# A change to a kernel

A Trainium2 kernel in raw Bass. Each change is traced through the code before it is run; then its result is given, and at the end why.

## The inputs

From the reference program:

~~~python
kernel_name = 'mk_adaln_d2_jaxref_r4_6a6db6'
~~~

The reference program's inputs, by name, type and shape:

~~~text
L0_attn_x: float32 [4, 1024, 256]
L0_attn_Wk: float32 [4, 128, 256]
L0_attn_Wq: float32 [4, 128, 256]
L0_attn_Wv: float32 [4, 128, 256]
L0_attn_W_out: float32 [256, 512]
L0_attn_b_out: float32 [256]
L0_ffn_weight: float32 [256, 256]
L0_ffn_bias: float32 [256]
L0_c: float32 [4, 256]
L0_wmod: float32 [256, 1536]
L1_attn_in_proj_w: float32 [256, 1024]
L1_attn_conv_w: float32 [512, 1, 4]
L1_attn_conv_b: float32 [512]
L1_attn_x_proj_w: float32 [512, 33]
L1_attn_dt_proj_w: float32 [1, 512]
L1_attn_dt_proj_b: float32 [512]
L1_attn_A_log: float32 [512, 16]
L1_attn_D_param: float32 [512]
L1_attn_c_proj_w: float32 [512, 256]
L1_ffn_wf: float32 [256, 256]
L1_ffn_uf: float32 [256, 256]
L1_ffn_bf: float32 [256]
L1_ffn_wi: float32 [256, 256]
L1_ffn_ui: float32 [256, 256]
L1_ffn_bi: float32 [256]
L1_ffn_wc: float32 [256, 256]
L1_ffn_uc: float32 [256, 256]
L1_ffn_bc: float32 [256]
L1_ffn_wo: float32 [256, 256]
L1_ffn_uo: float32 [256, 256]
L1_ffn_bo: float32 [256]
L1_ffn_in_c: float32 [256]
L1_c: float32 [4, 256]
L1_wmod: float32 [256, 1536]
~~~

## The kernel

This version passes the check below. Parts that the changes do not touch are left out, as marked.

~~~python
from collections import namedtuple
from contextlib import ExitStack
import concourse.bass as bass
from concourse import mybir
F32 = mybir.dt.float32
BF16 = mybir.dt.bfloat16
I32 = mybir.dt.int32
ALU = mybir.AluOpType
ACT = mybir.ActivationFunctionType
AX = mybir.AxisListType
P = 128
B, T, E = 4, 1024, 256
KE = E // P
# ... lines 14 to 18 left out
DI, NS = 512, 16
KD = DI // P
# ... lines 21 to 27 left out
G, TH, JH = 2 * B, 512, 4
STEPS = 2 * NS
LEAD = 5.25
FIRST, LAST = -STEPS - 8, STEPS * G + STEPS + 4
ATTEND, CHANNELS, CONVOLVE, PROJECT = -30, -20, -16, -12
TIMES = {
# ... lines 34 to 36 left out
    "pe_before": {"hn1_t0": -2.25, "hn1_t1": -2.25, "q0": -2, "k0": -2, "s0": 2, "q1": 2, "k1": 3.75, "v0": 5.25,
        "s1": 6, "att0": 7, "v1": 7, "att1": 10.25, "op0": 11, "op1": 11, "xd_t0": 20, "xd_t1": 20,
        "ffn": (20.5, 20.5), "hn3_t": (24, 24), "xb": (24.5, 24.5, 26.5, 26.5), "x_proj": 29},
    "pe_second": {"hn1_t0": 2.25, "hn1_t1": 2.25, "q0": 3, "k0": 3, "s0": 3, "q1": 3, "k1": 7.25, "v0": 8.25,
# ... lines 41 to 45 left out
    "act_before": {"hn1": (-3.5, -3.5), "hB1": (-2.25, -2.25), "q0": 0, "k0": 0, "q1": 3.25, "exp0a": 4.25,
# ... lines 47 to 49 left out
        "x_proj": 28.75, "first_decay": (35, 37.75), "softplus": (33.75, 34.25), "dt_copy": 37.75, "xc_silu": 28.5},
    "act_second": {"hn1": (-10.5, -10.5), "hB1": (6, 6), "q0": 6.25, "k0": 6.25, "q1": 7, "exp0a": 7,
# ... lines 52 to 54 left out
        "softplus": (33.75, 33.75), "dt_copy": 41.25, "xc_silu": 28.5},
# ... lines 56 to 77 left out
BLOCK_STEPS = NS // 2
LONG, LEAST = 1e25, 1e-20
RING = 4
Y, X0, X1, Y0 = 4, 5, 6, 7
FIRST_CONV = (X0, X1, Y0, 2)
OUT_ORDER = (3, 0, 1, 2)
LAST_CPROJ, LAST_GATE, LAST_PX, LAST_OM = (Y0, X0), (X1, 0, 1, 2, 3, Y), (Y0, Y), 0
# ... lines 85 to 88 left out
START = ["consts", "ident", "mask_step", "silu_c", "modcol_mm", "modcol", "modT", "modrow_mm", "modrow",
         "modrow_step", "masks_bf", "wq_step", "wq_mm", "ffnT", "negA", "c0", "halved", "dt_mm",
         "sp_first", "first_dt", "first_row", "sums_open", "wo_gated", "ffn_gated", "cp_gated"]
# ... lines 92 to 94 left out
MAMBA = ["pad", "xb_mm", "xc_init", "conv", "xc", "z_mm", "z_tanh", "z_ev", "bc_mm", "bc_sb", "softplus", "spare",
         "dt_copy", "u", "dt_cut", "first_decay", "to_add"]
SCAN = ["decay", "carry", "inp_part", "inp", "scan", "prod", "dx", "y", "gated"]
RECURRENT = ["cp_mm", "cp_tmp", "resA", "g_mm", "g_ev", "g_sig", "px_mm", "px", "c_f", "i_g", "c_new"]
END = ["om", "om_bias", "fin_add", "fin_tanh", "fin_gate_pool", "fin_gate_dve", "fin_sum", "out"]
LN = namedtuple("LN", "stats aggr step nb hn mm out")
SITES = ("ln1", "ln2", "ln3", "ln4")
def in_time(chains, scan_part, first, last):
    due = [next(c, None) for c in chains]
    for quarter in range(4 * first, 4 * last):
        for i, c in enumerate(chains):
            while due[i] is not None and due[i] <= quarter / 4:
                due[i] = next(c, None)
        scan_part(quarter // 4, quarter % 4)
def build(nc, d):
    with ExitStack() as ctx:
        def sb(name, shape, dt=F32):
            return ctx.enter_context(nc.sbuf_tensor(name, shape, dt))
        names = LOADS + STORES + START + ATTENTION + MAMBA + SCAN + RECURRENT + END
        S = namedtuple("S", names)(*[ctx.enter_context(nc.semaphore(n)) for n in names])
        ln = {site: LN(*[ctx.enter_context(nc.semaphore(site + "_" + n)) for n in LN._fields]) for site in SITES}
        brow_in = [ctx.enter_context(nc.semaphore(f"brow_in{i}")) for i in range(3)]
        crow_in = [ctx.enter_context(nc.semaphore(f"crow_in{i}")) for i in range(3)]
        fin_in = [ctx.enter_context(nc.semaphore(f"fin_in{i}")) for i in range(2)]
        pe, act, dve, pool, sp = nc.tensor, nc.scalar, nc.vector, nc.gpsimd, nc.sync
        ps = ctx.enter_context(nc.psum_tensor("ps", [P, 8, HALF], F32))
# ... lines 121 to 126 left out
        xpw = sb("xpw", [P, KD, 2 * NS + 1])
        cpw = sb("cpw", [P, KD, E])
# ... lines 129 to 131 left out
        negA = sb("negA", [P, KD, NS])
        bias_rows = sb("bias_rows", [P, 3, E])
        identF = sb("identF", [P, P])
# ... lines 135 to 163 left out
        def per_block(a, n):
            return a[:, 0:n].unsqueeze(2).broadcast_to([P, n, BLOCK])
# ... lines 166 to 169 left out
        K = [carve(JH * E) for _ in range(4)]
        qT, hn2 = K[0].rearrange("p (a t) -> p a t", a=2), rows_view(K[0])
        kT, scr, hn3 = K[1].rearrange("p (a t) -> p a t", a=2), K[1], rows_view(K[1])
        hn1, vs, xd = rows_view(K[2]), K[2].rearrange("p (a g v) -> p a g v", a=2, v=P), rows_view(K[2])
# ... lines 174 to 185 left out
        xb_flat = carve(KD * (TH + TAPS))
        xb = xb_flat.rearrange("p (k t) -> p k t", k=KD)
        xc_flat = carve((KD + 1) * TH)
        xc = cols_view(xc_flat)
        start_at = used[0]
        dt_flat, u_flat, sz_flat = carve(KD * TH), carve(KD * TH), carve(KD * TH)
        dt, u, sz = cols_view(dt_flat), cols_view(u_flat), cols_view(sz_flat)
        y2T = sz
        dtx = carve(TH)
        bc_sb = dtx[0:2 * NS + 1, :]
        inp_flat = carve(RING * 2 * TH)
        inp = inp_flat.rearrange("p (r q t) -> p r q t", r=RING, q=2)
        b_at, c_at = (carve(3 * 2 * TH).rearrange("p (r q t) -> p r q t", r=3, q=2) for _ in range(2))
        carried_flat = carve(KD * NS)
        first_decay = amax
        carried = carried_flat.rearrange("p (m i) -> p m i", i=2)
        wm = arena[:, start_at:start_at + 3 * KD * TH].rearrange("p (l k c) -> p l k c", l=2, k=KE)
# ... lines 203 to 209 stand in the diff
        xrs = [[wv_rows] + [rows_view(a) for a in (att_flat, hB1_flat)] + [xrows[(G - 2) % 3]],
               [rows_view(a) for a in (xb_flat[:, 0:JH * E], xb_flat[:, JH * E:2 * JH * E])] + [woT[:], xrows[(G - 1) % 3]]]
        gates1 = rowmod
        mod_d = nc.dram_tensor("mod_scratch", (B, 6, E), F32).ap()
        ffn_d = nc.dram_tensor("ffn_scratch", (P, KE, E), F32).ap()
        px_d = nc.dram_tensor("px_scratch", (G, TH, E), F32).ap()
        xr_d = nc.dram_tensor("xr_scratch", (G, TH, E), F32).ap()
        bc_d = nc.dram_tensor("bc_scratch", (G, 2 * NS + 1, TH), F32).ap()
        def two(a, q):
            return a[:, 2 * q:2 * q + 2, :]
        def two_rows(bank):
            return ps[:, bank, :].rearrange("p (j e) -> p j e", j=2)
        def last_tanh(b):
            return ps[:, LAST_TANH[b]:LAST_TANH[b] + 2, :].rearrange("p q (j e) -> p (q j) e", j=2)
        def vec(name, i=0):
            return vecs[:, VEC[name] + i:VEC[name] + i + 1]
        def before(h):
            return STEPS * (h - 1) - LEAD
        def after(g):
            return STEPS * (g + 1)
        def at_step(m):
            return m // STEPS, m % STEPS // BLOCK_STEPS, m % BLOCK_STEPS
        def states_of(m):
            return ps[:, 2 * (m % 2):2 * (m % 2) + 2, :]
        def xc_of(h, kd):
            return xc[:, kd + (h % 2 if kd == KD - 1 else 0), :]
        def xc_pair(h, p):
            return xc[:, 2:4 + h % 2:1 + h % 2, :] if p else xc[:, 0:2, :]
# ... lines 238 to 249 left out
        def sp_first():
# ... lines 251 to 263 left out
            sp.dma_start(bias_rows[:], d["bias_rows"].rearrange("(o a) e -> o a e", o=1).broadcast_to([P, 3, E])).then_inc(S.attn_in, 16)
# ... lines 265 to 267 left out
            sp.dma_start(xpw[:], d["xpw"]).then_inc(S.ssm_in, 16)
# ... lines 269 to 271 left out
            sp.dma_start(rowmod[:], mod_d[0:1, 0:4, :].broadcast_to([P, 4, E])).then_inc(S.rowmod_in, 16)
# ... lines 273 to 282 left out
            sp.dma_start(rowmod1[:], mod_d[0:1, 4:5, :].broadcast_to([P, 1, E])).then_inc(S.gate1_in, 16)
            yield PROJECT
            sp.wait_ge(S.bc_sb, 1)
            sp.dma_start(bc_d[0], bc_sb).then_inc(S.bc_out, 16)
        def sp_before(h):
# ... lines 288 to 293 left out
            if h >= 3:
                sp.wait_ge(S.xr_out, 16 * (h - 2))
                sp.wait_ge(ln["ln4"].hn, 2 * (h - 2))
            sp.dma_start(xrows[h % 3], half_rows(h)).then_inc(S.xrow_in, 16)
            if h % 2 == 0:
                sp.wait_ge(S.xbias, 2 * h)
                sp.wait_ge(S.res1, 2 * h)
                sp.dma_start(rowmod[:], mod_d[h // 2:h // 2 + 1, 0:4, :].broadcast_to([P, 4, E])).then_inc(S.rowmod_in, 16)
# ... lines 302 to 305 left out
            sp.wait_ge(S.bc_sb, h + 1)
            sp.dma_start(bc_d[h], bc_sb).then_inc(S.bc_out, 16)
            yield t + T["dt_in"]
            sp.wait_ge(S.bc_out, 16 * (h + 1))
            sp.dma_start(dtx, bc_d[h, 2 * NS:2 * NS + 1, :].broadcast_to([P, TH])).then_inc(S.dtx_in, 16)
        def sp_after(g):
# ... lines 312 to 316 left out
            if g % 2:
# ... lines 318 to 320 left out
                sp.dma_start(rowmod1[:], mod_d[b:b + 1, 4:5, :].broadcast_to([P, 1, E])).then_inc(S.gate1_in, 16)
# ... lines 322 to 324 left out
                sp.dma_start(px_d[g].rearrange("(p j) e -> p j e", j=JH), px).then_inc(S.px_out, 16)
        def sp_out(hf, b):
            sp.dma_start(d["out"][b, TH * hf:TH * (hf + 1), :].rearrange("(p j) e -> p j e", j=JH),
                         xrs[hf][b]).then_inc(S.out, 16)
        def sp_final():
            yield after(G - 2) + 31
            for n, b in enumerate(OUT_ORDER):
                sp.wait_ge(S.fin_sum, n + 1)
                sp_out(0, b)
            sp.wait_ge(S.fin_gate_pool, B + 2)
            sp_out(1, 0)
            for n, b in enumerate((1, 2)):
                sp.wait_ge(S.fin_sum, B + n + 1)
                sp_out(1, b)
            for q in range(2):
                sp.wait_ge(S.fin_sum, B + 3 + q)
                sp.dma_start(d["out"][B - 1, TH:T, :].rearrange("(p j) e -> p j e", j=JH)[:, 2 * q:2 * q + 2, :],
# ... lines 342 to 348 stand in the diff
                sp.dma_start(c_at[:, m % 3, :, :], bc_d[h:h + 1, NS + 2 * i:NS + 2 * i + 2, :].broadcast_to([P, 2, TH])).then_inc(crow_in[m % 3], 16)
            m = step + 4
            if quarter == 0 and 0 <= m < G * STEPS:
                h, kd, i = at_step(m)
                if m % STEPS == 0:
                    sp.wait_ge(S.bc_out, 16 * (h + 1))
# ... lines 355 to 362 stand in the diff
            chains = [sp_first()] + [sp_after(g) for g in range(G - 1)] + [sp_before(h) for h in range(1, G)]
            in_time(chains + [sp_final()], sp_scan, FIRST, LAST)
            sp.wait_ge(S.out, 16 * (2 * B + 1))
        def pe_transposes(src, k, bank, done):
            for j in range(JH):
                x = pe.transpose(ps[:, bank, j * P:(j + 1) * P], src[:, j, k * P:(k + 1) * P], identF[:])
            x.then_inc(done, 1)
        def pe_modulation_columns(vectors, bank):
            for v in vectors:
                l, s, c = COLVECS[v]
                for w, idx in enumerate((s, c)):
                    for kk in range(KE):
                        col = (v * 2 + w) * KE + kk
                        for k in range(KE):
                            x = pe.matmul(ps[:, bank, col * B:(col + 1) * B],
                                          wm[:, l, k, idx * E + kk * P:idx * E + (kk + 1) * P], cTin[:, l, k, :],
                                          start=(k == 0), stop=(k == KE - 1))
# ... lines 380 to 386 left out
        def pe_idle(n):
            for _ in range(n):
                pe.matmul(ps[:, 3, :], identF[:], wqT[:, 0:2, :, :].rearrange("p h k v -> p (h k v)"), start=True, stop=True,
                          skip_group_check=True)
        def pe_first():
# ... lines 392 to 396 left out
            pe.wait_ge(ln["ln1"].hn, 2)
            pe_transposes(hn1, 0, X0, ln["ln1"].mm)
            pe_transposes(hn1, 1, X1, ln["ln1"].mm)
            pe.wait_ge(S.wq_in, 16)
            pe.wait_ge(ln["ln1"].out, 2)
# ... lines 402 to 405 left out
            pe_heads(wkT, 0, X1, S.k_mm)
# ... lines 407 to 414 left out
            pe_values(0, Y0)
# ... lines 416 to 418 left out
            pe_values(1, X1)
# ... lines 420 to 428 left out
            pe_op(0, 1, X1)
# ... lines 430 to 432 left out
            for k in range(KE):
                for jo in range(2):
                    x = pe.transpose(ps[:, Y0, (k * 2 + jo) * P:(k * 2 + jo + 1) * P],
                                     wqd[:, jo * E + k * P:jo * E + (k + 1) * P], identF[:])
# ... lines 437 to 439 left out
            pe.matmul(ps[:, Y, :], identF[:], wqT[:, 0:2, :, :].rearrange("p h k v -> p (h k v)"), start=True, stop=True,
# ... lines 441 to 445 left out
            pe_transposes(xd, 0, X0, S.xd_mm)
            pe.wait_ge(S.wq_step, NQUANT + 1)
            pe_transposes(xd, 1, X1, S.xd_mm)
            pe.wait_ge(S.ffn_gated, 1)
            pe.wait_ge(S.xdT, 2)
            pe_ffn(0)
            pe_ffn(1)
            pe_idle(4)
            pe.wait_ge(ln["ln3"].hn, 2)
            pe.wait_ge(S.res1, 2)
            pe_transposes(hn3, 0, X0, ln["ln3"].mm)
            pe_transposes(hn3, 1, X1, ln["ln3"].mm)
            pe_idle(1)
            yield CONVOLVE
            pe.wait_ge(S.ssm_in, 32)
            pe.wait_ge(ln["ln3"].out, 2)
            for kd in range(KD):
                if kd == 3:
# ... lines 464 to 482 stand in the diff
                    x = pe.matmul(ps[:, bank, cols[0]:cols[1]], w[:, h, k, :], hB1[:, k, 0:TH:TH // (cols[1] - cols[0])],
                                  start=(k == 0), stop=(k == KE - 1))
            x.then_inc(done, 1)
        def pe_values(a, bank):
            for g, h, dil, o in ([(g, 0, 1, g) for g in range(4)] if a == 0 else
                                 [(0, 1, 2, 0), (1, 1, 2, 1), (2, 2, 4, 0), (3, 3, 4, 0)]):
                for k in range(KE):
                    x = pe.matmul(ps[:, bank, g * P:(g + 1) * P], hB1[:, k, o * P * dil:(o + 1) * P * dil:dil],
                                  wvT[:, h, k, :], start=(k == 0), stop=(k == KE - 1))
            x.then_inc(S.v_mm, 1)
        def pe_scores(a, bank):
            for g in range(4):
                h = 0 if a == 0 else (1, 1, 2, 3)[g]
                o = ps[:, bank, g * P:(g + 1) * P]
                pe.matmul(o, kT[:, a, g * P:(g + 1) * P], qT[:, a, g * P:(g + 1) * P], start=True, stop=False)
                x = pe.matmul(o, identB[:], masks[:, h, :], start=False, stop=True)
# ... lines 499 to 508 left out
                for h in hs:
                    step = (4, 2, 1, 1)[h]
                    x = pe.matmul(ps[:, bank, (j % 2) * E:(j % 2 + 1) * E],
                                  heads[h][:, j * step // 4:P * step:step], woT[:, h, :],
                                  start=(h == 0), stop=(h == hs[-1]))
            x.then_inc(S.op_mm, 1)
        def pe_ffn(q):
            for j in (2 * q, 2 * q + 1):
                for k in range(KE):
                    x = pe.matmul(ps[:, X0 + q, (j % 2) * E:(j % 2 + 1) * E], hB1[:, k, j * P:(j + 1) * P],
                                  ffnT[:, k, :], start=(k == 0), stop=(k == KE - 1))
            x.then_inc(S.ffn_mm, 1)
        def pe_channels(kd, bank):
            for k in range(KE):
                x = pe.matmul(ps[:, bank, :], inw[:, k, kd * P:(kd + 1) * P], hB3[:, k, :],
                              start=(k == 0), stop=(k == KE - 1))
            x.then_inc(S.xb_mm, 1)
# ... lines 526 to 538 stand in the diff
            yield t + T["k0"]
            pe_heads(wkT, 0, X1, S.k_mm)
            yield t + T["s0"]
            pe.wait_ge(S.q_ev, 2 * h + 1)
            pe.wait_ge(S.k_ev, 2 * h + 1)
            pe_scores(0, X0)
            yield t + T["q1"]
            pe_heads(wqT, 1, X1, S.q_mm)
            yield t + T["k1"]
            pe.wait_ge(S.q_ev, 2 * h + 2)
            pe_heads(wkT, 1, X1, S.k_mm)
            yield t + T["v0"]
            pe.wait_ge(S.k_ev, 2 * h + 2)
            pe_values(0, X1)
            yield t + T["s1"]
            pe.wait_ge(S.e_ev, 2 * h + 1)
            pe_scores(1, X0)
            yield t + T["att0"]
            pe.wait_ge(S.v_ev, 2 * h + 1)
            pe_attended(0, X1)
# ... lines 559 to 564 left out
            pe_attended(1, X1)
# ... lines 566 to 569 left out
            pe_op(h, 1, X1)
# ... lines 571 to 573 left out
            pe_transposes(xd, 0, X0, S.xd_mm)
            yield t + T["xd_t1"]
            pe_transposes(xd, 1, X1, S.xd_mm)
# ... lines 577 to 581 left out
            for k in range(KE):
                yield t + T["hn3_t"][k]
                pe.wait_ge(ln["ln3"].hn, 2 * h + 2)
                pe.wait_ge(S.ffn_tmp, 2 * (h - 1) + k + 1)
                pe_transposes(hn3, k, X0 + k, ln["ln3"].mm)
            for kd in range(KD):
# ... lines 588 to 594 left out
            for kd in range(KD):
                if kd != 1:
                    pe.wait_ge(S.xc, 4 * h + max(kd + 1, 3))
                x = pe.matmul(ps[0:2 * NS + 1, X0, :], xpw[:, kd, :], xc_of(h, kd), start=(kd == 0), stop=(kd == KD - 1))
            x.then_inc(S.bc_mm, 1)
        def pe_z(h, kd):
            for k in range(KE):
                x = pe.matmul(ps[:, Y0, :], inw[:, k, DI + kd * P:DI + (kd + 1) * P], hB3[:, k, :],
# ... lines 603 to 622 left out
        def pe_last():
            g = G - 1
            t = STEPS * g
            def c_proj(kd, q):
                for j in (2 * q, 2 * q + 1):
                    x = pe.matmul(ps[:, LAST_CPROJ[q], (j % 2) * E:(j % 2 + 1) * E], y2T[:, kd, j:TH:JH], cpw[:, kd, :],
                                  start=(kd == 0 and j % 2 == 0), stop=(kd == KD - 1), skip_group_check=True)
                return x
            for q in range(2):
                yield t + 30 + q / 2
                if q == 0:
                    pe.wait_ge(S.gated, 4 * g + KD - 1)
# ... lines 635 to 638 left out
                for kd in range(KD - 1):
# ... lines 640 to 645 left out
            for q in range(2):
                c_proj(KD - 1, q).then_inc(S.cp_mm, 1)
# ... lines 648 to 650 left out
            pe.wait_ge(ln["ln4"].hn, 2 * g + 2)
            for k in range(KE):
                pe_transposes(hnA, k, LAST_CPROJ[k], ln["ln4"].mm)
# ... lines 654 to 667 left out
        def pe_after(g):
            t = after(g)
            if g >= 0:
                for q in range(2):
# ... lines 672 to 674 left out
                    if q:
                        pe.wait_ge(S.cp_tmp, 2 * g + 1)
                    elif g:
                        pe.wait_ge(S.px, 2 * g)
                    else:
                        pe.wait_ge(S.z_ev, 4)
                        pe.wait_ge(S.rest_in, 16 * 9)
                    for j in (2 * q, 2 * q + 1):
                        for kd in range(KD):
                            x = pe.matmul(ps[:, Y0, (j % 2) * E:(j % 2 + 1) * E], y2T[:, kd, j:TH:JH], cpw[:, kd, :],
                                          start=(kd == 0), stop=(kd == KD - 1))
                    x.then_inc(S.cp_mm, 1)
            for kd in range(KD):
                yield t + TIMES["pe_after"]["z"][kd]
                if kd:
                    pe.wait_ge(S.z_ev, 4 * (g + 1) + kd)
# ... lines 691 to 697 stand in the diff
            if g < 0:
                return
            yield t + TIMES["pe_after"]["hnA_t0"]
            pe.wait_ge(ln["ln4"].hn, 2 * g + 2)
            pe.wait_ge(S.z_ev, 4 * (g + 1) + 4)
            pe_transposes(hnA, 0, Y0, ln["ln4"].mm)
            yield t + TIMES["pe_after"]["hnA_t1"]
            pe.wait_ge(ln["ln4"].out, 2 * g + 1)
            pe_transposes(hnA, 1, Y0, ln["ln4"].mm)
            for n in range(6):
                yield t + TIMES["pe_after"]["gate_x"][n]
                if n:
                    pe.wait_ge(S.g_ev, 6 * g + n)
                else:
                    pe.wait_ge(ln["ln4"].out, 2 * g + 2)
                pe_gate_x(n, Y0, True)
# ... lines 714 to 719 left out
                pe_gate_c(n, Y0, g, False).then_inc(S.g_mm, 1)
            for q in range(2):
# ... lines 722 to 726 left out
                pe_px(q, Y0)
            if g == G - 2:
                yield t + TIMES["pe_after"]["om"]
                pe.wait_ge(S.c_new, g + 1)
                pe.wait_ge(S.bc_sb, G)
                pe.wait_ge(S.xc, 4 * G)
# ... lines 733 to 737 left out
        def pe_scan(step, quarter):
            m = step - 1
            if not 0 <= m < G * STEPS or quarter % 2:
                return
            g, kd, i = at_step(m)
            q = quarter // 2
# ... lines 744 to 747 left out
            x = pe.matmul(ps[:, Y, :], identF[:], inp[:, m % RING, q, :], start=False, stop=(i == BLOCK_STEPS - 1 and q == 1),
# ... lines 749 to 754 left out
        def act_ln_rows(site, dst, src, h, j):
# ... lines 756 to 759 left out
            x.then_inc(L.hn, 1)
# ... lines 761 to 767 left out
        def act_first():
# ... lines 769 to 771 left out
            act.wait_ge(ln["ln1"].nb, 1)
            act_ln_rows("ln1", hn1, xin, 0, 2)
            act.wait_ge(S.modT, 1)
            act.wait_ge(ln["ln1"].mm, 1)
            act_ln_cols("ln1", hB1, X0, 0, 0, 0, True)
            act.wait_ge(S.small_in, 32)
            act.activation(negA[:], negA[:], ACT.Exp).then_inc(S.negA, 1)
# ... lines 779 to 781 left out
            act.activation(kT[:, 0, :], ps[:, X1, :], ACT.Copy).then_inc(S.k_ev, 1)
# ... lines 783 to 789 left out
            act_values(0, 0, Y0)
# ... lines 791 to 795 left out
            act_values(0, 1, X1)
# ... lines 797 to 799 left out
            act.activation(wscr, ps[:, Y0, :], ACT.Copy).then_inc(S.ffnT, 1)
            yield CHANNELS
            for k in range(KE):
                act.wait_ge(S.xd_mm, k + 1)
                act.activation(hB1[:, k, :], ps[:, X0 + k, :], ACT.Copy).then_inc(S.xdT, 1)
            act.wait_ge(ln["ln3"].nb, 1)
            act_ln_rows("ln3", hn3, xrows[0], 0, 2)
            act.wait_ge(S.modT, 3)
            act.wait_ge(ln["ln3"].mm, 1)
            act_ln_cols("ln3", hB3, X0, 0, 4, 0, False)
            yield CONVOLVE
            act.wait_ge(S.pad, 1)
            for kd in range(KD):
                act.wait_ge(S.xb_mm, kd + 1)
                act_channels(kd, FIRST_CONV[kd])
            act_table(ACT.Silu, 0)
            for p in range(2):
                act_silu(0, p)
# ... lines 818 to 830 stand in the diff
            act.activation(spare_col, half_col, func).then_inc(S.spare, 1)
        def act_silu(h, p):
            act.wait_ge(S.conv, conv_done(h, 2 * p + 1, TAPS - 2))
            act.activation(xc_pair(h, p), xc_pair(h, p), ACT.Silu).then_inc(S.xc, 2)
        def act_softplus(kd, out, row):
            return act.activation(out, row, ACT.Softplus, bias=vec("dtb", kd), scale=vec("dtw", kd))
        def act_exp(a, bank, g0):
            for g in (g0, g0 + 1):
                i = 4 * a + g
                x = act.activation(prob[:, a, g, :], ps[:, bank, g * P:(g + 1) * P], ACT.Exp, bias=smax[:, i:i + 1],
                                   accum_out=ssum[:, i:i + 1])
            if g0:
                x.then_inc(S.e_ev, 1)
        def act_values(h, a, bank):
            act.wait_ge(S.v_mm, 2 * h + a + 1)
            act.wait_ge(S.rsum, 2 * h + a + 1)
            for g in range(4):
# ... lines 848 to 857 left out
        def act_before(h):
            t, b = before(h), h // 2
            T = TIMES["act_second" if h == 1 else "act_before"]
            for j in (0, 2):
                yield t + T["hn1"][j // 2]
                if j == 0:
                    act.wait_ge(S.xd_mm, 2 * h)
                act.wait_ge(ln["ln1"].nb, h + 1)
                act_ln_rows("ln1", hn1, xin, h, j)
            for k in range(KE if h > 1 else 0):
                yield t + T["hB1"][k]
                act.wait_ge(ln["ln1"].mm, 2 * h + k + 1)
                act_ln_cols("ln1", hB1, X0 + k, k, 0, b, True)
# ... lines 871 to 875 left out
            act.activation(kT[:, 0, :], ps[:, X1, :], ACT.Copy).then_inc(S.k_ev, 1)
            yield t + T["q1"]
            act.wait_ge(S.q_mm, 2 * h + 2)
            act.activation(qT[:, 1, :], ps[:, X1, :], ACT.Copy, scale=NORM).then_inc(S.q_ev, 1)
# ... lines 880 to 889 left out
            act.activation(kT[:, 1, :], ps[:, X1, :], ACT.Copy).then_inc(S.k_ev, 1)
            yield t + T["v0"]
            act_values(h, 0, X1)
# ... lines 893 to 899 left out
            act.activation(att[:, 0, :], ps[:, X1, :], ACT.Copy).then_inc(S.att_ev, 1)
# ... lines 901 to 904 left out
            act_attended(X1)
# ... lines 906 to 928 left out
            for k in range(KE):
                yield t + T["hB3"][k]
                act.wait_ge(S.z_mm, 4 * h)
                act.wait_ge(ln["ln3"].mm, 2 * h + k + 1)
                act_ln_cols("ln3", hB3, X0 + k, k, 4, b, False)
            for kd in range(KD):
# ... lines 935 to 942 left out
            act.wait_ge(S.bc_mm, h + 1)
            act.wait_ge(S.bc_out, 16 * h)
            act.activation(bc_sb, ps[0:2 * NS + 1, X0, :], ACT.Copy).then_inc(S.bc_sb, 1)
            yield t + T["softplus"][0]
            act.wait_ge(S.xc, 4 * h + 4)
            act.wait_ge(S.dtx_in, 16 * h)
            act.wait_ge(S.u, 2 * h)
            for kd in range(2):
                x = act_softplus(kd, dt[:, kd, :], dtx)
            x.then_inc(S.softplus, 1)
            yield t + T["softplus"][1]
            for kd in range(2, KD):
                x = act_softplus(kd, xb[:, kd, 0:TH], dtx)
            x.then_inc(S.softplus, 1)
# ... lines 957 to 962 left out
            act.wait_ge(S.decay, STEPS * h)
            act.wait_ge(S.softplus, 2 * h + 2)
            act.activation(two(dt, 1), two(xb, 1)[:, :, 0:TH], ACT.Copy).then_inc(S.dt_copy, 1)
        def act_first_decay(h, p):
            act.wait_ge(S.softplus, 2 * h + p + 1)
            if p:
                act.wait_ge(S.to_add, 2 * (h // 2) + 1)
            for kd in (2 * p, 2 * p + 1):
                x = act.activation(first_decay[:, kd % 2 * NS:(kd % 2 + 1) * NS], negA[:, kd, :], ACT.Exp,
                                   scale=(xb if p else dt)[:, kd, 0:1])
            x.then_inc(S.first_decay, 1)
        def act_after(g):
            t = after(g)
            if g >= 0:
                for q in range(2):
                    yield t + TIMES["act_after"]["cp_ev"][q]
                    act.wait_ge(S.cp_mm, 2 * g + q + 1)
                    act.activation(two(tmpA, q), two_rows(Y0), ACT.Copy).then_inc(S.cp_tmp, 1)
            for kd in range(KD):
# ... lines 982 to 985 left out
                act.activation(sz[:, kd, :], ps[:, Y0, :], ACT.Tanh, scale=0.5).then_inc(S.z_tanh, 1)
# ... lines 987 to 995 left out
            for k in range(KE):
                yield t + TIMES["act_after"]["hA"][k]
                act.wait_ge(ln["ln4"].mm, 2 * g + k + 1)
                act_ln_cols("ln4", hA, Y0, k, 8, g // 2, False)
            for n in range(6):
# ... lines 1001 to 1007 left out
                act_gate(n, Y0)
# ... lines 1009 to 1012 left out
            for q in range(2):
                yield t + TIMES["act_after"]["px"][q]
                act.wait_ge(S.px_mm, 2 * g + q + 1)
                act.activation(two(px, q), two_rows(Y0), ACT.Copy).then_inc(S.px, 1)
# ... lines 1017 to 1020 left out
        def act_loads(hf):
            t = STEPS * (G - 1)
            if hf == 0:
# ... lines 1024 to 1027 left out
                for b in range(B):
                    yield t + 2.5 + b / 4
                    act.dma_start(gates1[:, b, :], mod_d[b:b + 1, GB1, :].broadcast_to([P, E])).then_inc(fin_in[0], 16)
# ... lines 1031 to 1048 left out
        def act_last():
            g = G - 1
            yield STEPS * G + 1
# ... lines 1052 to 1054 left out
            act.wait_ge(ln["ln4"].mm, 2 * g + 1)
            act_ln_cols("ln4", hA, LAST_CPROJ[0], 0, 8, g // 2, False)
            act.wait_ge(S.c_new, g)
            for n in range(6):
                act.wait_ge(S.g_mm, 6 * g + n + 1)
                act_gate(LAST_ORDER[n], LAST_GATE[n])
            act.wait_ge(S.g_ev, 6 * g + 6)
            act.wait_ge(ln["ln4"].out, 2 * g + 2)
            for b in range(B):
                if b in LAST_TANH:
                    act.wait_ge(S.fin_add, B + b + 1)
                    act.activation(last_tanh(b), pxs[1][b], ACT.Tanh).then_inc(S.fin_tanh, 1)
                else:
                    act_out(1, b, b)
        def act_decay(m):
            if not 0 <= m < G * STEPS:
                return
            g, kd, i = at_step(m)
            if m == 0:
# ... lines 1074 to 1080 stand in the diff
                act.wait_ge(S.first_dt, 2)
            elif kd % 2 == 0 and i == 0:
                act.wait_ge(S.dt_cut, 2 * g + kd // 2 + 1)
            for q in range(2):
                x = act.activation(ps[:, 2 * (m % 2) + q, :], dt[:, kd, :], ACT.Exp, scale=negA[:, kd, 2 * i + q:2 * i + q + 1])
            x.then_inc(S.decay, 1)
        def act_scan(step, quarter):
            if quarter or not -1 <= step < G * STEPS:
                return
            m = step - 1
            if m >= 0:
                act.wait_ge(S.prod, m + 1)
                if m // STEPS % 2 == 0:
                    act.activation(carried[:, m % STEPS, :], states_of(m)[:, :, TH - 1], ACT.Copy).then_inc(S.carry, 1)
                    act.wait_ge(S.carry, STEPS * (m // STEPS // 2) + m % STEPS + 1)
            act_decay(step + 1)
            if m >= 0 and m % BLOCK_STEPS == 0:
# ... lines 1098 to 1100 left out
                else:
                    act.wait_ge(S.sums_open, 1)
                    act.wait_ge(S.halved, 1)
# ... lines 1104 to 1126 left out
        def dve_ln_rows(site, dst, src, h):
# ... lines 1128 to 1132 left out
            x.then_inc(L.hn, 1)
# ... lines 1134 to 1175 left out
        def dve_gate_row(v, n):
            row, sign = modr[:, v, :], msgn[:, v, :]
            dve.tensor_scalar(sign, row, 0.0, 2.0, ALU.is_ge, ALU.mult).then_inc(S.modrow_step, 1)
# ... lines 1179 to 1181 left out
            dve.tensor_tensor(row, row, sign, ALU.mult).then_inc(S.modrow_step, 1)
            dve.wait_ge(S.modrow_step, n + 3)
            dve.scalar_tensor_tensor(row, row, 0.25, sign, ALU.max, ALU.mult).then_inc(S.modrow_step, 1)
# ... lines 1185 to 1194 left out
        def dve_branch(site, mm, done, q, h, bank):
            xrow = xrows[h % 3]
            dve.wait_ge(mm, 2 * h + q + 1)
# ... lines 1198 to 1218 left out
        def dve_z(h, kd):
            dve.wait_ge(S.z_tanh, 4 * h + kd + 1)
            dve.scalar_tensor_tensor(sz[:, kd, :], sz[:, kd, :], 1.0, ps[:, Y0, :], ALU.add, ALU.mult).then_inc(S.z_ev, 1)
        def dve_first():
            yield ATTEND
            dve.wait_ge(S.xin, 32)
            dve_stats("ln1", xin, 0)
            dve_moments("ln1", 0)
            dve_eps("ln1", 0)
            dve_ln_rows("ln1", hn1, xin, 0)
            dve_modulation_columns((0,), 0, 1)
            dve.wait_ge(S.modT, 1)
            dve.wait_ge(ln["ln1"].mm, 2)
            dve_ln_cols("ln1", hB1, X1, 1, 0, 0, True)
# ... lines 1233 to 1237 left out
            dve.tensor_copy(identB[:], identF[:]).then_inc(S.masks_bf, 1)
# ... lines 1239 to 1252 left out
            for k in range(KE):
                dve.tensor_copy(cT[:, k, :], vec("c0", k).broadcast_to([P, T])).then_inc(S.c0, 1)
# ... lines 1255 to 1260 left out
            for j in range(JH):
                x = dve.scalar_tensor_tensor(hn2[:, j, :], xrows[0][:, j, :], mv[:, j, 0:1], rowmod[:, CB0, :], ALU.subtract, ALU.mult)
                if j >= 1:
                    x.then_inc(S.n2a if j == 3 else ln["ln2"].hn, 1)
# ... lines 1265 to 1273 left out
            dve.tensor_tensor(ffnT[:], ps[:, Y0, :].rearrange("p (k e) -> p k e", k=KE),
                              rowmod[:, GB0:GB0 + 1, :].broadcast_to([P, KE, E]), ALU.mult).then_inc(S.ffn_gated, 1)
# ... lines 1276 to 1278 left out
            dve.tensor_tensor(xrows[0], xrows[0], gbias[:].unsqueeze(1).broadcast_to([P, JH, E]), ALU.add).then_inc(S.xbias, 1)
# ... lines 1280 to 1285 left out
            dve_ln_rows("ln3", hn3, xrows[0], 0)
            dve.wait_ge(S.modT, 3)
            dve.wait_ge(ln["ln3"].mm, 2)
            dve_ln_cols("ln3", hB3, X1, 1, 4, 0, False)
            dve.wait_ge(S.modrow, 3)
            dve_gate_row(GA1, 9)
            dve_gate_row(GB1, 13)
            dve.wait_ge(S.modrow_step, 17)
            dve.tensor_scalar(modr[:, GA1, :], modr[:, GA1, :], 0.5, None, ALU.mult).then_inc(S.modrow_step, 1)
            yield CONVOLVE
            for p in (0, 2):
                for tap in range(TAPS - 1):
                    if p and tap == TAPS - 2:
                        dve.wait_ge(S.ffn_out, 16)
                    for kd in (p, p + 1):
                        dve_tap(0, kd, tap, FIRST_CONV[kd])
            yield PROJECT
# ... lines 1303 to 1321 stand in the diff
            dve.memset(dt[:, 1:2, 0:1], LONG).then_inc(S.first_dt, 1)
        def dve_before(h):
            t = before(h)
            T = TIMES["dve_second" if h == 1 else "dve_before"]
            xrow = xrows[h % 3]
            yield t + T["ln1_stats"]
            dve.wait_ge(S.xin, 32 * (h + 1))
            dve_stats("ln1", xin, h)
            yield t + T["ln1_moments"]
            dve_moments("ln1", h)
            for a in range(2):
                yield t + T["smax"][a]
                dve_smax(a, 2 * h + a + 1, X0)
                yield t + T["rsum"][a]
                dve_rsum(a, 2 * h + a + 1)
            yield t + T["ln2_stats"]
            dve.wait_ge(S.res0, 2 * h + 2)
# ... lines 1339 to 1357 left out
            for pair in range(2):
                for tap in range(TAPS - 1):
# ... lines 1360 to 1362 left out
                    for kd in (2 * pair, 2 * pair + 1):
                        if tap == TAPS - 2:
                            if kd < KD - 1:
                                dve.wait_ge(S.dx, 4 * (h - 1) + kd + 1)
                            elif h >= 2:
                                dve.wait_ge(S.dx, 4 * (h - 2) + kd + 1)
                        dve_tap(h, kd, tap, X0 + kd % 2)
        def dve_after(g):
# ... lines 1371 to 1376 left out
            for kd in range(KD):
# ... lines 1378 to 1382 left out
        def dve_final():
            t = after(G - 2)
            om = ps[:, X0:X0 + 2, :].rearrange("p q (j e) -> p (q j) e", j=2)
            for n, b in enumerate(OUT_ORDER):
                yield t + 28.5 + n / 2
                if n == 0:
# ... lines 1389 to 1391 left out
                    dve.tensor_tensor(om, om, bias_rows[:, 2:3, :].broadcast_to([P, JH, E]), ALU.add).then_inc(S.om_bias, 1)
# ... lines 1393 to 1402 left out
        def dve_last():
            g = G - 1
            xrow = xrows[g % 3]
            yield STEPS * G + 1
# ... lines 1407 to 1412 left out
            dve.wait_ge(ln["ln4"].mm, 2 * g + 2)
            dve_ln_cols("ln4", hA, LAST_CPROJ[1], 1, 8, g // 2, False)
            dve.wait_ge(fin_in[1], 16 * 6)
            for b in range(B - 1):
                x = dve.tensor_tensor(pxs[1][b], pxs[1][b], bias_rows[:, 2:3, :].broadcast_to([P, JH, E]), ALU.add)
# ... lines 1418 to 1441 left out
            for n, b in enumerate(LAST_TANH):
                dve.wait_ge(S.fin_tanh, B + b + 1)
                dve.tensor_tensor(last_tanh(b), last_tanh(b), gates1[:, b:b + 1, :].broadcast_to([P, JH, E]), ALU.mult).then_inc(S.fin_gate_dve, 1)
# ... lines 1445 to 1449 left out
        def px_bias(q):
            dve.wait_ge(S.px_mm, 2 * (G - 1) + q + 1)
            dve.tensor_tensor(two(px, q), two_rows(LAST_PX[q]), bias_rows[:, 2:3, :].broadcast_to([P, 2, E]), ALU.add).then_inc(S.px, 1)
# ... lines 1453 to 1457 left out
        def dve_scan(step, quarter):
            m = step
            if quarter == 3 and m % BLOCK_STEPS == 0 and 0 < m < G * STEPS or quarter == 2 and m == G * STEPS:
                dve_gate(m - 1)
            if not 0 <= m < G * STEPS:
                return
            if quarter == 0:
                dve.wait_ge(S.inp, m + 1)
                dve.wait_ge(S.decay, m + 1)
                for q in (slice(0, 2),) if m else (slice(0, 1), slice(1, 2)):
                    states = states_of(m)[:, q, :].rearrange("p q t -> p (q t)")
                    x = dve.tensor_tensor_scan(states, states, inp[:, m % RING, q, :].rearrange("p q t -> p (q t)"), 0.0,
                                               ALU.mult, ALU.add)
                x.then_inc(S.scan, 1)
            elif quarter == 2:
                dve.wait_ge(S.scan, m + 1)
                dve.wait_ge(crow_in[m % 3], 16 * (m // 3 + 1))
                dve.tensor_tensor(inp[:, m % RING, :, :], states_of(m), c_at[:, m % 3, :, :], ALU.mult).then_inc(S.prod, 1)
# ... lines 1476 to 1496 left out
        def pool_bias_to_residual(gate, which, n, xrow):
            pool.tensor_tensor(gbias[:], rowmod[:, gate, :], bias_rows[:, which, :], ALU.mult).then_inc(S.gbias, 1)
            pool.wait_ge(S.gbias, n)
            pool.tensor_tensor(xrow, xrow, gbias[:].unsqueeze(1).broadcast_to([P, JH, E]), ALU.add).then_inc(S.xbias, 1)
# ... lines 1501 to 1503 left out
        def pool_gate_weights(w, gate, n, done):
            pool.tensor_tensor(w[:], w[:], rowmod[:, gate:gate + 1, :].broadcast_to([P, n, E]), ALU.mult).then_inc(done, 1)
# ... lines 1506 to 1513 left out
        def pool_first():
            yield ATTEND
            pool.memset(identF[:], 0.0).then_inc(S.ident, 1)
# ... lines 1517 to 1519 left out
            pool.wait_ge(S.ident, 1)
            pool.affine_select(out=identF[:], in_=identF[:], compare_op=ALU.not_equal, fill=1.0, base=0,
                               pattern=[[-1, P]], channel_multiplier=1).then_inc(S.ident, 1)
            pool.memset(att3[:], 0.0).then_inc(S.consts, 1)
            pool.wait_ge(S.mask_step, 1)
            pool_mask(0)
            pool.wait_ge(S.consts, 3)
            pool_power("ln1", 0)
            for step in (1, 2):
                pool.wait_ge(S.mask_step, 1 + 4 * step)
                pool_mask(step)
            pool.wait_ge(S.small_in, 32)
            pool.tensor_scalar(vecs[:, VEC["bf"]:VEC["bf"] + 4], vecs[:, VEC["bf"]:VEC["bf"] + 4], 0.5, None, ALU.mult).then_inc(S.halved, 1)
            pool.wait_ge(S.rowmod_in, 16)
            pool.wait_ge(S.attn_in, 48)
            pool_gate_weights(woT, GA0, HEADS, S.wo_gated)
# ... lines 1536 to 1547 stand in the diff
        def pool_before(h):
            t = before(h)
            T = TIMES["pool_second" if h == 1 else "pool_before"]
            xrow = xrows[h % 3]
            if h % 2 == 0:
                b = h // 2
                yield t + T["wo_gate"]
                pool.wait_ge(S.rowmod_in, 16 * (b + 1))
                pool.wait_ge(S.wo_in, 16 * b)
                pool_gate_weights(woT, GA0, HEADS, S.wo_gated)
                yield t + T["ffn_gate"]
                pool.wait_ge(S.ffn_in, 16 * b)
                pool_gate_weights(ffnT, GB0, KE, S.ffn_gated)
            yield t + T["ln1_rstd"]
            pool_rstd("ln1", h)
            yield t + T["ga_bias"]
            if h == 1:
# ... lines 1565 to 1575 left out
            pool.wait_ge(ln["ln2"].hn, 2 * h + 2)
            pool.tensor_tensor(hn2, hn2, rowmod[:, CB0:CB0 + 1, :].broadcast_to([P, JH, E]), ALU.mult).then_inc(S.n2a, 1)
            yield t + T["n2b"]
            pool.wait_ge(S.n2a, h + 1)
            pool.tensor_tensor(hn2, hn2, rowmod[:, SB0:SB0 + 1, :].broadcast_to([P, JH, E]), ALU.add).then_inc(S.n2b, 1)
# ... lines 1581 to 1598 left out
            for p in range(2):
                yield t + T["u"][p]
                own = slice(2 * p, 2 * p + 2)
                pool.wait_ge(S.softplus, 2 * h + p + 1)
                pool.wait_ge(S.xc, 4 * h + 4)
                pool.tensor_tensor(u[:, own, :], two(xb, 1)[:, :, 0:TH] if p else two(dt, 0), xc_pair(h, p), ALU.mult).then_inc(S.u, 1)
                yield t + T["cut"][p]
                if h % 2:
                    own = slice(2 * p * NS, 2 * (p + 1) * NS)
                    pool.wait_ge(S.first_decay, 2 * (h // 2) + p + 1)
                    pool.wait_ge(S.carry, STEPS * (h // 2) + STEPS // 2 * (p + 1))
# ... lines 1610 to 1614 left out
        def pool_after(g):
            t = after(g)
            if g % 2 == 0:
# ... lines 1618 to 1623 left out
                pool.tensor_tensor(cpw[:], cpw[:], rowmod1[:].broadcast_to([P, KD, E]), ALU.mult).then_inc(S.cp_gated, 1)
# ... lines 1625 to 1642 left out
        def pool_out(hf, b, n):
# ... lines 1644 to 1646 left out
            pool.tensor_tensor(x, x, gates1[:, b:b + 1, :].broadcast_to([P, JH, E]), ALU.mult).then_inc(S.fin_gate_pool, 1)
        def pool_final():
            for n, b in enumerate(OUT_ORDER):
                yield after(G - 2) + 29.5 + n / 2
                pool_out(0, b, n)
        def pool_last():
            yield STEPS * G + 1
            pool_power("ln4", G - 1)
            pool_out(1, 0, 0)
            pool.wait_ge(S.fin_gate_pool, B + 1)
            pool.tensor_tensor(xrs[1][0], xrs[1][0], pxs[1][0], ALU.add).then_inc(S.fin_gate_pool, 1)
            pool_out(1, B - 1, B - 1)
        def pool_scan(step, quarter):
            m = step + 2
            if quarter or not 1 <= m < G * STEPS:
                return
            h, kd, i = at_step(m)
            if m == 1:
# ... lines 1665 to 1671 stand in the diff
            if h % 2:
                x.then_inc(S.inp_part, 1)
                pool.wait_ge(S.inp_part, STEPS * (h // 2) + m % STEPS + 1)
                pool.wait_ge(S.to_add, 2 * (h // 2) + kd // 2 + 1)
                x = pool.tensor_tensor(inp[:, m % RING, :, 0], inp[:, m % RING, :, 0], carried[:, m % STEPS, :], ALU.add)
            x.then_inc(S.inp, 1)
        def pool_program():
            chains = [pool_first()] + [pool_after(g) for g in range(G - 1)] + [pool_before(h) for h in range(1, G)]
            chains += [pool_last()]
            in_time(chains + [pool_final()], pool_scan, FIRST, LAST)
        pe_program()
        act_program()
        dve_program()
        pool_program()
        sp_program()
def layout(inputs):
# ... lines 1688 to 1695 left out
    conv = a["L1_attn_conv_w"].reshape(KD, P, TAPS).transpose(1, 0, 2).reshape(P, KD * TAPS)
    out = {
# ... lines 1698 to 1708 left out
        "inw": cols(a["L1_attn_in_proj_w"]), "xpw": cols(a["L1_attn_x_proj_w"]),
# ... lines 1710 to 1728 left out
~~~

## The check

Each version is built for the chip and then run in the instruction-level simulator with its race detector on. The run must end, and the outputs must be finite and agree with the reference within bounds. A version can fail by a data race, a semaphore race, a deadlock, NaN or inf, wrong values, a read of memory that it has not written, or a refusal by the build. The simulator fills memory that was never written with NaN and refuses most reads of bytes that still belong to an earlier tile.

## Change 1, to the kernel above

~~~diff
--- before.py
+++ after.py
@@ -203,7 +203,6 @@
         modr = inp_flat[0:B, 4 * TH:4 * TH + 6 * E].rearrange("b (v e) -> b v e", e=E)
         msgn = inp_flat[0:B, 0:6 * E].rearrange("b (v e) -> b v e", e=E)
         maskf = inp_flat[:, 6 * E:6 * E + HEADS * P].rearrange("p (h m) -> p h m", h=HEADS)
-        dtw_rep = inp_flat[:, 4 * TH + 6 * E:4 * TH + 6 * E + KD * P].rearrange("p (k m) -> p k m", k=KD)
         wn, wqd, wscr = (xc_flat[:, 2 * E * i:2 * E * (i + 1)] for i in range(3))
         wq_rows, wk_rows, wv_rows = (w[:].rearrange("p j k v -> p j (k v)") for w in (wqT, wkT, wvT))
         pxs = [[rows_view(a) for a in K[0:3]] + [px], [wq_rows, wk_rows, inw[:, 0, :].rearrange("p (j e) -> p j e", e=E), px]]
@@ -342,7 +341,7 @@
                              two(xrs[1][B - 1], q)).then_inc(S.out, 16)
         def sp_scan(step, quarter):
             m = step + 2
-            if quarter == 0 and 0 <= m < G * STEPS:
+            if quarter == 0 and 1 <= m < G * STEPS:
                 h, kd, i = at_step(m)
                 if m >= 3:
                     sp.wait_ge(S.prod, m - 2)
@@ -355,8 +354,7 @@
                 if m >= 3:
                     sp.wait_ge(S.inp, m - 2)
                 if m == 0:
-                    sp.dma_start(b_at[:, 0, 0, :], bc_d[0, 0:1, :].broadcast_to([P, TH])).then_inc(S.first_row, 16)
-                    sp.dma_start(b_at[:, 0, 1, :], bc_d[0, 1:2, :].broadcast_to([P, TH])).then_inc(brow_in[0], 16)
+                    sp.dma_start(c_at[:, 0, :, :], bc_d[0:1, NS:NS + 2, :].broadcast_to([P, 2, TH])).then_inc(crow_in[0], 16)
                 else:
                     sp.dma_start(b_at[:, m % 3, :, :], bc_d[h:h + 1, 2 * i:2 * i + 2, :].broadcast_to([P, 2, TH])).then_inc(brow_in[m % 3], 16)
         def sp_program():
@@ -464,19 +462,24 @@
                     pe.wait_ge(S.modrow, 2)
                 pe_channels(kd, FIRST_CONV[kd])
             yield PROJECT
-            pe.wait_ge(S.halved, 2)
             pe.wait_ge(S.modcol, 2)
             pe.wait_ge(S.modrow, 3)
             pe_idle(3)
-            for p in (0, 2):
-                for kd in (p, p + 1):
-                    pe.wait_ge(S.xc, kd + 1)
-                    x = pe.matmul(ps[0:2 * NS + 1, 0, :], xpw[:, kd, :], xc[:, kd, :], start=(kd == 0), stop=(kd == KD - 1))
-                if p:
-                    x.then_inc(S.bc_mm, 1)
-                for kd in (p, p + 1):
-                    x = pe.matmul(ps[:, 1, :], dtw_rep[:, kd, :], xc[:, kd, :], start=(kd == 0), stop=(kd == KD - 1))
-            x.then_inc(S.dt_mm, 1)
+            for kd in range(KD):
+                pe.wait_ge(S.xc, kd + 1)
+                x = pe.matmul(ps[0:2 * NS + 1, 0, :], xpw[:, kd, :], xc[:, kd, :], start=(kd == 0), stop=(kd == KD - 1))
+            x.then_inc(S.bc_mm, 1)
+            pe.wait_ge(ln["ln1"].hn, 4)
+            for k in range(KE):
+                pe_transposes(hn1, k, X0 + k, ln["ln1"].mm)
+            pe.wait_ge(S.bc_sb, 1)
+            pe_row(2 * NS, 1).then_inc(S.dt_mm, 1)
+            for q in range(2):
+                pe_row(q, 2 + q).then_inc(S.first_row, 1)
+            yield 2.5
+            pe_row(2 * NS, Y0).then_inc(S.dt_mm, 1)
+        def pe_row(row, bank):
+            return pe.matmul(ps[:, bank, :], identF[0:2 * NS + 1, row:row + 1].broadcast_to([2 * NS + 1, P]), bc_sb, start=True, stop=True)
         def pe_heads(w, a, bank, done):
             for h, cols in ((0, [0, TH]),) if a == 0 else ((1, [0, 256]), (2, [256, 384]), (3, [384, 512])):
                 for k in range(KE):
@@ -526,13 +529,14 @@
         def pe_before(h):
             t = before(h)
             T = TIMES["pe_second" if h == 1 else "pe_before"]
-            yield t + T["hn1_t0"]
-            pe.wait_ge(S.bc_sb, h)
-            pe.wait_ge(ln["ln1"].hn, 2 * h + 2)
-            pe_transposes(hn1, 0, X0, ln["ln1"].mm)
-            yield t + T["hn1_t1"]
-            pe.wait_ge(S.xc, 4 * h)
-            pe_transposes(hn1, 1, X1, ln["ln1"].mm)
+            if h > 1:
+                yield t + T["hn1_t0"]
+                pe.wait_ge(S.bc_sb, h)
+                pe.wait_ge(ln["ln1"].hn, 2 * h + 2)
+                pe_transposes(hn1, 0, X0, ln["ln1"].mm)
+                yield t + T["hn1_t1"]
+                pe.wait_ge(S.xc, 4 * h)
+                pe_transposes(hn1, 1, X1, ln["ln1"].mm)
             yield t + T["q0"]
             pe.wait_ge(ln["ln1"].out, 2 * h + 2)
             pe_heads(wqT, 0, X0, S.q_mm)
@@ -691,7 +695,7 @@
                 elif g >= 0:
                     pe.wait_ge(S.cp_tmp, 2 * g + 2)
                 else:
-                    pe.wait_ge(S.xc, 4)
+                    pe.wait_ge(S.softplus, 2)
                 if kd == 0:
                     pe.wait_ge(ln["ln3"].out, 2 * (g + 1) + 2)
                 pe_z(g + 1, kd)
@@ -818,13 +822,14 @@
             yield PROJECT
             act_table(ACT.Softplus, 1)
             act.wait_ge(S.dt_mm, 1)
-            for kd in range(KD):
-                x = act_softplus(kd, dt[:, kd, :], ps[:, 1, :])
-                if kd == 0:
-                    x.then_inc(S.sp_first, 1)
-                elif kd % 2:
+            act_softplus(0, dt[:, 0, :], ps[:, 1, :]).then_inc(S.sp_first, 1)
+            act_table(ACT.Exp, 2)
+            yield 3
+            act.wait_ge(S.dt_mm, 2)
+            for kd in range(1, KD):
+                x = act_softplus(kd, dt[:, kd, :], ps[:, Y0, :])
+                if kd % 2:
                     x.then_inc(S.softplus, 1)
-            act_table(ACT.Exp, 2)
         def act_table(func, n):
             if n:
                 act.wait_ge(S.spare, n)
@@ -1074,7 +1079,7 @@
                 act.wait_ge(S.negA, 2)
                 act.wait_ge(S.modrow, 3)
                 act.wait_ge(S.bc_sb, 1)
-                act.wait_ge(S.softplus, 2)
+                act.wait_ge(S.sp_first, 1)
             elif m == 1:
                 act.wait_ge(S.dt_cut, 1)
             elif m == BLOCK_STEPS:
@@ -1303,19 +1308,19 @@
             dve.wait_ge(S.bc_mm, 1)
             dve.tensor_copy(bc_sb, ps[0:2 * NS + 1, 0, :]).then_inc(S.bc_sb, 1)
             dve.wait_ge(S.xc, 4)
-            dve.wait_ge(S.sp_first, 1)
-            dve.tensor_tensor(u[:, 0, :], dt[:, 0, :], xc[:, 0, :], ALU.mult).then_inc(S.first_dt, 1)
             for k in range(KE):
                 dve.wait_ge(ln["ln1"].mm, 3 + k)
                 dve_ln_cols("ln1", hB1, X0 + k, k, 0, 0, True)
+            dve.wait_ge(S.sp_first, 1)
+            dve.tensor_tensor(u[:, 0, :], dt[:, 0, :], xc[:, 0, :], ALU.mult).then_inc(S.first_dt, 1)
             dve.wait_ge(S.first_dt, 1)
             for q in range(2):
-                dve.wait_ge(brow_in[0] if q else S.first_row, 16)
-                x = dve.tensor_tensor(inp[:, 0, q, :], u[:, 0, :], b_at[:, 0, q, :], ALU.mult)
+                dve.wait_ge(S.first_row, q + 1)
+                x = dve.tensor_tensor(inp[:, 0, q, :], u[:, 0, :], ps[:, 2 + q, :], ALU.mult)
             x.then_inc(S.inp, 1)
             dve.wait_ge(S.decay, 1)
             dve.memset(dt[:, 0:1, 0:1], LONG).then_inc(S.dt_cut, 1)
-            yield 1
+            yield 5
             dve.wait_ge(S.softplus, 1)
             dve.tensor_tensor(u[:, 1, :], dt[:, 1, :], xc[:, 1, :], ALU.mult).then_inc(S.u, 1)
             dve.wait_ge(S.u, 1)
@@ -1536,12 +1541,12 @@
             pool.wait_ge(S.xrow_in, 16)
             pool_bias_to_residual(GA0, 0, 1, xrows[0])
             pool.wait_ge(S.ssm_in, 32)
-            pool.tensor_copy(dtw_rep, xpw[:, :, 2 * NS:2 * NS + 1].broadcast_to([P, KD, P])).then_inc(S.halved, 1)
             pool_power("ln2", 0)
             yield CHANNELS
             pool_power("ln3", 0)
             yield 6
             pool.wait_ge(S.softplus, 2)
+            pool.wait_ge(S.first_dt, 2)
             pool.tensor_tensor(two(u, 1), two(dt, 1), xc_pair(0, 1), ALU.mult).then_inc(S.u, 1)
             pool.wait_ge(S.u, 2)
             pool.memset(dt[:, 2:4, 0:1], LONG).then_inc(S.dt_cut, 1)
@@ -1665,7 +1670,7 @@
                 pool.wait_ge(S.inp, 1)
             if i == 0 and (kd == 2 or h and kd == 0 or m == BLOCK_STEPS):
                 pool.wait_ge(S.u, 2 * h + kd // 2 + 1)
-            pool.wait_ge(brow_in[m % 3], 16 * (m // 3 + 1))
+            pool.wait_ge(brow_in[m % 3], 16 * (m // 3 + (m % 3 > 0)))
             if m >= RING:
                 pool.wait_ge(S.y, 2 * (m - RING) + 2)
             x = pool.tensor_tensor(inp[:, m % RING, :, :], u[:, kd:kd + 1, :].broadcast_to([P, 2, TH]), b_at[:, m % 3, :, :], ALU.mult)
~~~

### Trace

1. The diff in order, briefly.
 - `dtw_rep`, a view of `inp_flat`, is removed.
 - `sp_scan`: the `c_at` load for m = 0 moves to the `step + 4` block. The two b-row loads of m = 0 go.
 - `pe_first`: `dt_mm` comes from `pe_row` on `bc_sb` (bank 1, later Y0). Rows 0 and 1 go to banks 2 and 3. The h = 1 `hn1` transposes move here (X0, X1).
 - `pe_before`: those transposes are skipped for h = 1.
 - `pe_after(-1)`: z waits `softplus` 2 instead of `xc` 4.
 - `act_first`: one softplus early from bank 1, three at time 3 from Y0.
 - `act_decay(0)`: waits `sp_first` 1.
 - `dve_first`: column norm moves earlier, `inp` slot 0 comes from PSUM, and `yield 1` becomes `yield 5`.
 - `pool_first`: the `dtw_rep` copy is gone and a wait on `first_dt` 2 is added.
 - `pool_scan`: the `brow_in` count changes.

2. Row counts. `b_at` loads now start at m = 1. `brow_in[0]` gets 16 at m = 3 and 32 at m = 6. The wait `16 * (m // 3 + (m % 3 > 0))` gives 16 at m = 3 and 32 at m = 6. For m = 1, 2 it gives 16, for m = 4 it gives 32, and for m = 255 (slot 0) it gives 16*85, with loads at 3..255 numbering 85. All match. `crow_in[0]` gets 16 from m = 0 at step -4, then m = 3 from the first block, so DVE's `16 * (m // 3 + 1)` holds. The moved load follows `sp.wait_ge(S.bc_out, 16)`, so `bc_d[0]` has landed.

3. Is `pe_row` legal? The stationary operand is `identF[0:33, row:row+1].broadcast_to([33, P])` and the moving one is `bc_sb`, [33, 512] fp32. The output is [128, 512] fp32, exactly one bank. Both operands start at partition 0 and are in SBUF. The zero step is a free-dimension step. The Trainium skill (TensorE page) limits column step only for fast weight load, and that is off for FP32. With row = 32, output[p, t] = bc_sb[32, t], the same dt row that `dtw_rep` against `xc` gave. The other 32 products are 0 times finite values, all written by `dve.tensor_copy(bc_sb, ...)`.

4. Is `bc_sb` still intact at time 2.5? It aliases `dtx[0:33]`. The next writer is ACT for h = 1, behind `act.wait_ge(S.bc_mm, h + 1)` = 2, and that increment comes from a later PE matmul. The skill's TensorE page says matmuls complete in program order, so the read at 2.5 is over. The `dtx` DMA is later still, behind `bc_out` 32.

5. X0 and X1 for the early transposes. The last users are `pe_channels` 0 and 1, with ACT and DVE reads. PE passes `S.xc` 4 in the projection loop. `xc` comes from the silu, which waits `conv_done`, and it follows the ACT channel copies on the same FIFO queue. The reads are therefore finished. `hn1` itself is guarded by `pe.wait_ge(ln["ln1"].hn, 4)`. ACT supplies counts 3 and 4 at -5.25-10.5 = -15.75, ahead of its `dt_mm` wait at -12. `ln1.mm` becomes 3 and 4, which DVE awaits. `pe_before(1)` adds none, and h = 2 still needs 5 and 6.

6. Could this order deadlock? PE waits `hn` 4, which needs the h = 1 statistics. Those chain times are left out. In the old code DVE's PROJECT part already waited `ln1.mm` 3 and 4, hence the same statistics, so its stats must precede that point in its queue. Pool's m = 1 waited on `inp` 1 behind them too. PE then waits `bc_sb` 1; DVE supplies it before its `ln1.mm` waits. ACT waits `dt_mm` 1, then gives `sp_first` 1. DVE waits that after the column norm. No cycle here.

7. Banks 2 and 3. Bank 2 was FIRST_CONV[3], closed by `xc` 4; bank 3 carries PE's idle matmuls, ordered on PE. DVE reads `ps[:, 2 + q, :]` after `first_row` 1 and 2, with one PSUM operand each. The next writer is `act_decay(1)` at step 0. It waits `dt_cut` 1, and that increment belongs to DVE's memset, queued behind both reads. VectorE is strict FIFO per the skill's PSUM page, so the reads precede the Exp write.

8. Banks 0 and 1. `act_decay(0)` overwrites both. Bank 0's reader is closed by `act.wait_ge(S.bc_sb, 1)`, and the only reader of the dt row in bank 1 is softplus 0, closed by `act.wait_ge(S.sp_first, 1)`. That wait also covers the read of `dt[:, 0, :]`. No later softplus reads bank 1 now. DVE's memset of `dt[:, 0:1, 0:1]` waits `decay` 1 and follows `first_dt` 1.

9. Y0 at 2.5 has no wait. Its previous contents were conv channel 2, finished by `xc` 4. ACT waits `dt_mm` 2 and reads Y0 three times. kd = 1 gives `softplus` 1, kd = 3 gives 2. The next writer is `pe_z(0, 0)`, now behind `softplus` 2, so the last read is complete. The old `xc` 4 wait was already met earlier on PE.
 Question: might z on PE or ACT be queued before 2.5 or 3, closing a loop? Those TIMES entries are left out. For g >= 0, z follows both c-projections and `cp_tmp`. These follow `dve_gate` at quarter 3 of step 32(g+1), which is offset 0.75. The printed order is consistent with later z times but does not prove them.

10. The recurrence up to time 6. PE blocks at s0 (-2.25) until ACT evacuates q0 and k0 at 1.0. ACT reaches that after `decay(1)`, which needs only DVE's `dt_cut` 1. ACT's q1 is at 1.75, PE's k1 at 2.0. PE then issues the Y0 row at 2.5; its scan at step 2 needs `prod` 2, available from DVE step 1. ACT at 3 gets `dt_mm` 2. DVE at 5 gets `softplus` 1, writes u[1], gives `u` 1 and `first_dt` 2. Pool at 6 gets `softplus` 2 and `first_dt` 2, then gives `u` 2 and `dt_cut` 2. ACT first needs `dt[:, 1, :]` at m = 8 (step 7) under `first_dt` 2, and dt[2] at m = 16 under `dt_cut` 2. Pool's m = 8 runs at step 6 after `u` 1. Everything arrives in time.

11. Semaphore order. DVE and Pool both increment `S.u` and `S.dt_cut`. Pool's increments now follow `first_dt` 2, itself after DVE's `u` 1 and `dt_cut` 1, so no count can be met by the wrong one. `first_row` is now incremented by PE only. `spare` sees Silu, Softplus, Exp as 1, 2, 3, with waits 1 and 2 satisfied in order. The later softplus after an Exp is a function switch, covered by the compiler's table loads.

12. `halved` now stops at 1 unless an unseen line adds more. The visible remaining wait is `act.wait_ge(S.halved, 1)`, met by Pool's bias halving. PE's `xpw` read is covered by `ssm_in` 32 at CONVOLVE. Removing `dtw_rep` removes accesses to `inp` slot 3.

13. Weighing. The riskiest new access is the Exp write on banks 2 and 3 against DVE's row reads; `act.wait_ge(S.dt_cut, 1)` closes it. Remaining doubt is the unprinted z times and the zero-step stationary operand. No printed line yields a fault, so the forecast is a pass.

Verdict before the run: it passes the check (chance of passing: 82 in 100).

### Result

The version passed the check.

## Why change 1 passed

A near version failed with a semaphore race:

~~~text
SemaphoreRace: DVE (I-5433) waits for semaphore $188 u >= 1, which can be met by DVE (I-5431) (incremented it to 1) and also by Pool (I-7914) (incremented it to 2): on hardware the wait may pass after either.
~~~

From that version to this one:

~~~diff
--- before.py
+++ after.py
@@ -1547,4 +1547,5 @@
             yield 6
             pool.wait_ge(S.softplus, 2)
+            pool.wait_ge(S.first_dt, 2)
             pool.tensor_tensor(two(u, 1), two(dt, 1), xc_pair(0, 1), ALU.mult).then_inc(S.u, 1)
             pool.wait_ge(S.u, 2)
~~~

The weak place is the shared counter `S.u`. DVE writes `u[:, 1, :]`, increments `u`, then runs `dve.wait_ge(S.u, 1)`. Pool increments the same counter for `two(u, 1)`. Change 1 moves the DVE part from `yield 1` to `yield 5`, while Pool's part stays at `yield 6`.

With only `pool.wait_ge(S.softplus, 2)`, Pool's increment is not ordered after DVE's. The near version's message says so: DVE I-5433 waits for `u >= 1`, which DVE I-5431 or Pool I-7914 can meet.

The added `pool.wait_ge(S.first_dt, 2)` closes this. The second `first_dt` increment sits on DVE's `memset(dt[:, 1:2, 0:1], LONG)`, after the wait on `u`. Pool can therefore only take `u` from 1 to 2 once DVE's wait has passed. The deciding rule, that one wait must not be meetable by either of two unordered increments, comes from the message.

In the kernel before the change, the same two increments were likely ordered through the ring. Before its time 6, Pool builds m = 7, which waits `S.y` at 2 * (7 - 4) + 2 = 8, so for m = 3. That follows DVE's work of step 3, queued behind its `yield 1` part. At `yield 5` this no longer reaches far enough. The PE lines that increment `S.y` are left out.

The trace in hindsight. The forecast was right. Step 11 decided it: "Pool's increments now follow `first_dt` 2, itself after DVE's `u` 1 and `dt_cut` 1" is exactly the ordering that the near version lacks. Step 13 ranks the Exp write on banks 2 and 3 as the riskiest access and does not return to `S.u`.

Step 6 (statistics times), step 9 (z times) and step 10 (PE's need of `prod` 2) rested on left-out lines. The pass settles for the simulator that the queue order has no deadlock, that Y0 is free when the row is written, and that the build accepts the zero-step stationary operand. It settles nothing about the chip.

To carry over. When a change delays one engine's increment of a counter that two engines share, check that the other engine's increment is still ordered after it; an order that came only through a ring of buffers may no longer reach that far.
